# A change to a kernel

A Trainium2 kernel in Tile for eight cores. Each change is traced through the code before it is run; then its result is given, and at the end why.

## The inputs

From the reference program:

~~~python
kernel_name = 'mk_metaformer_d1_conv_nhwc256_r2_977fab'
~~~

The reference program's inputs, by name, type and shape, before any split over the cores:

~~~text
x: bfloat16 [4, 32, 32, 128]
L0_conv_w_offset: bfloat16 [3, 3, 128, 27]
L0_conv_b_offset: bfloat16 [27]
L0_conv_filt: bfloat16 [128, 128, 3, 3]
L0_ffn_gate_w: bfloat16 [128, 8]
L0_ffn_gate_b: bfloat16 [8]
L0_ffn_W1: bfloat16 [8, 128, 256]
L0_ffn_b1: bfloat16 [8, 256]
L0_ffn_W2: bfloat16 [8, 256, 128]
L0_ffn_b2: bfloat16 [8, 128]
~~~

## The kernel

This version passes the check below.

~~~python
import numpy as np
import concourse.bass as bass
from concourse import mybir
F32 = mybir.dt.float32
BF16 = mybir.dt.bfloat16
F16 = mybir.dt.float16
ALU = mybir.AluOpType
ACT = mybir.ActivationFunctionType
CORES = 8
TILES = 4
CHUNKS = 6
E = 8
def input_shard_spec():
    return {"x": (("core_a", "core_b"), None, None, None)}
def kernel(tc, ins, outs):
    nc = tc.nc
    out = outs[0]
    x = ins["x"].rearrange("b h w c -> (b h w) c")
    p = np.arange(128)
    a, w = p // 32, p % 32
    base = np.zeros((128, 27), np.float32)
    base[:, 0:9] = (a + 2)[:, None]
    base[:, 9:18] = w[:, None] + (np.arange(9) % 3)[None, :] - 1
    tie = np.tile(-1e-6 * np.arange(8, dtype=np.float32), (128, 1))
    const_np = np.concatenate(
        [
            np.eye(128, dtype=np.float32),
            base,
            np.tile(np.arange(32, dtype=np.float32), (128, 1)),
            tie,
            a[:, None],
            a[:, None] + 4,
            np.ones((128, 1)),
        ],
        axis=1,
    ).astype(np.float32)
    const_dram = nc.inline_tensor(np.ascontiguousarray(const_np), name="const_tab")
    flags_np = np.full((2, CHUNKS + 1), 1e-6, np.float32)
    flags_np[1, CHUNKS] = 16
    flags_np[0, CHUNKS] = 0
    flags_np[0, 0] = 3e38
    flags_np[1, CHUNKS - 1] = 3e38
    flags_dram = nc.inline_tensor(flags_np, name="flag_tab")
    zeros_dram = nc.inline_tensor(np.zeros((1, 1024), np.float32), name="zero_tab")
    with (
        tc.sbuf_pool(name="cst", bufs=1) as cst,
        tc.sbuf_pool(name="wk", bufs=2) as wk,
        tc.sbuf_pool(name="big", bufs=1) as big,
        tc.psum_pool(name="pA", bufs=1) as pA,
        tc.psum_pool(name="pB", bufs=5) as pB,
        tc.psum_pool(name="pO", bufs=2) as pO,
        tc.manual_schedule(),
    ):
        nc.scalar.preload_act_table(ACT.Gelu)
        pid = nc.sync.partition_id()
        half = pid % 2
        xl = big.tile([128, CHUNKS, 128], BF16, name="xl")
        flags = cst.tile([128, CHUNKS + 1], F32, name="flags")
        cf = cst.tile([128, 198], F32, name="cf")
        woff = cst.tile([128, 9, 27], BF16, name="woff")
        boff = cst.tile([128, 27], BF16, name="boff")
        filt = cst.tile([128, 1152], BF16, name="filt")
        gw = cst.tile([128, 8], BF16, name="gw")
        gbb = cst.tile([128, 8], BF16, name="gbb")
        gwb = cst.tile([128, 8], BF16, name="gwb")
        w1b = cst.tile([128, 8, 256], BF16, name="w1b")
        b2p = cst.tile([128, 128], BF16, name="b2p")
        w1 = cst.tile([128, 8, 256], BF16, name="w1")
        w2 = cst.tile([128, 8, 2, 128], BF16, name="w2")
        warm = cst.tile([128, 512], BF16, name="warm")
        nc.vector.memset(warm[:], 0.5)
        for i in range(15):
            pw = pB.tile([128, 512], F32, name="pw", tag="B")
            nc.tensor.matmul(pw[:], lhsT=warm[:, 0:128], rhs=warm[:], start=True, stop=True)
        nc.scalar.dma_start(out=cf[:], in_=const_dram[:, :])
        nc.sync.dma_start(
            out=xl[:, 1:5, :], in_=x[bass.ds(half * 512, 512), :].rearrange("(j p) c -> p j c", p=128)
        )
        nc.sync.dma_start(
            out=xl[:, 0:6:5, :],
            in_=x[bass.ds(half * 384, 640), :].rearrange("(g p) c -> p g c", p=128)[:, 0:5:4, :],
        )
        nc.sync.dma_start(out=flags[:], in_=flags_dram[bass.ds(half, 1), :].broadcast_to([128, CHUNKS + 1]))
        nc.scalar.dma_start(out=woff[:], in_=ins["L0_conv_w_offset"].rearrange("i j c o -> c (i j) o"))
        nc.scalar.dma_start(
            out=boff[:], in_=ins["L0_conv_b_offset"].rearrange("(a o) -> a o", a=1).broadcast_to([128, 27])
        )
        nc.sync.dma_start(out=filt[:], in_=ins["L0_conv_filt"].rearrange("f c i j -> f (c i j)"))
        nc.sync.dma_start(out=w1[:], in_=ins["L0_ffn_W1"].rearrange("e d h -> d e h"))
        nc.sync.dma_start(
            out=w1b[:],
            in_=ins["L0_ffn_W1"][:, 0:1, :].rearrange("e a h -> a e h").broadcast_to([128, 8, 256]),
        )
        nc.sync.dma_start(out=w1[0:1], in_=ins["L0_ffn_b1"].rearrange("(a e) h -> a e h", a=1))
        nc.sync.dma_start(
            out=w1b[0:1].rearrange("a e h -> a (e h)"), in_=zeros_dram[:, :].bitcast(BF16)
        )
        nc.sync.dma_start(out=gw[:], in_=ins["L0_ffn_gate_w"][:, :])
        nc.sync.dma_start(out=gwb[:], in_=ins["L0_ffn_gate_w"][0:1, :].broadcast_to([128, 8]))
        nc.sync.dma_start(
            out=gbb[:], in_=ins["L0_ffn_gate_b"].rearrange("(a o) -> a o", a=1).broadcast_to([128, 8])
        )
        nc.gpsimd.memset(b2p[:], 0.0)
        nc.sync.dma_start(out=b2p[0:8, :], in_=ins["L0_ffn_b2"][:, :])
        nc.sync.dma_start(out=w2[:], in_=ins["L0_ffn_W2"].rearrange("e (k h) d -> h e k d", k=2))
        ident = cst.tile([128, 128], F16, name="ident")
        identb = cst.tile([128, 128], BF16, name="identb")
        basec = cst.tile([128, 27], F32, name="basec")
        mhalf = cst.tile([128, 8], F32, name="mhalf")
        iota = cf[:, 155:187]
        lo_y, hi_y, ones = cf[:, 195:196], cf[:, 196:197], cf[:, 197:198]
        xT = [big.tile([128, CHUNKS, 4, 32], F16, name=f"xT{i}") for i in range(3)]
        xTr = [v[:].rearrange("c j r w -> c (j r) w") for v in xT]
        Z = [[big.tile([128, 3, 128], F16, name=f"Z{ki}_{j}") for j in range(5)] for ki in range(3)]
        filtT = cst.tile([128, 9, 128], F16, name="filtT")
        offA = big.tile([128, TILES, 27], F32, name="offA")
        off = [offA[:, t] for t in range(TILES)]
        mkA = big.tile([128, TILES, 9], F32, name="mkA")
        okA = big.tile([128, TILES, 9], F32, name="okA")
        tres = [big.tile([128, 2, 128], F32, name=f"tres{q}") for q in range(2)]
        xn2T = [big.tile([128, 2, 128], F16, name=f"xn2T{q}") for q in range(2)]
        xn2s = [big.tile([128, 128], F16, name=f"xn2_{t}") for t in range(TILES)]
        cwp = [big.tile([128, 2, 128], F16, name=f"cwp{q}") for q in range(2)]
        cws = [big.tile([128, 2, 8], F32, name=f"cw{q}") for q in range(2)]
        w1c = cst.tile([128, 8, 256], F16, name="w1c")
        gwc = cst.tile([128, 8], F16, name="gwc")
        gbt = cst.tile([128, 8], F32, name="gbt")
        nc.gpsimd.memset(mhalf[:], -0.5)
        nc.gpsimd.memset(xTr[0][:, :, 0:1], 0.0)
        nc.gpsimd.memset(xTr[2][:, :, 31:32], 0.0)
        nc.vector.tensor_copy(ident[:], cf[:, 0:128])
        nc.gpsimd.tensor_copy(identb[:], cf[:, 0:128])
        nc.gpsimd.tensor_tensor(basec[:], cf[:, 128:155], boff[:], ALU.add)
        GROUPS = [slice(1, 3), slice(3, 5), slice(0, 6, 5)]
        mv = [big.tile([128, 2, 2], F32, name=f"mv{g}") for g in range(3)]
        rs = [big.tile([128, 2], F32, name=f"rs{g}") for g in range(3)]
        nm = [big.tile([128, 2], F32, name=f"nm{g}") for g in range(3)]
        xn = [big.tile([128, 2, 128], F16, name=f"xn{g}") for g in range(3)]
        pxs = [None] * 3
        def ln_stats(g):
            xg = xl[:, GROUPS[g], :]
            st = wk.tile([128, 2, 6], F32, name="st")
            for i in range(2):
                nc.vector.bn_stats(st[:, i, :], xg[:, i, :])
            for i in range(2):
                nc.vector.bn_aggr(mv[g][:, i, :], st[:, i, :])
            if g < 2:
                nc.vector.tensor_scalar_add(rs[g][:], mv[g][:, :, 1], 1e-6)
            else:
                nc.vector.tensor_tensor(rs[g][:], mv[g][:, :, 1], flags[:, 0:6:5], ALU.add)
            nc.gpsimd.tensor_tensor(rs[g][:], rs[g][:], mhalf[:, 0:2], ALU.pow)
        def ln_norm(g):
            xg = xl[:, GROUPS[g], :]
            nc.vector.scalar_tensor_tensor(nm[g][:], mv[g][:, :, 0], -1.0, rs[g][:], ALU.mult, ALU.mult)
            px = pB.tile([128, 2, 4, 32], F16, name="px", tag="B")
            nc.scalar.activation(xn[g][:, 1, :], xg[:, 1, :], ACT.Identity, bias=nm[g][:, 1:2], scale=rs[g][:, 1:2])
            nc.vector.tensor_scalar(xn[g][:, 0, :], xg[:, 0, :], rs[g][:, 0:1], nm[g][:, 0:1], ALU.mult, ALU.add)
            for i in range(2):
                nc.tensor.transpose(px[:, i].rearrange("c r w -> c (r w)"), xn[g][:, i, :], ident[:])
            pxs[g] = px
        def ln_copy(g):
            px, sl = pxs[g], GROUPS[g]
            nc.scalar.copy(xT[1][:, sl], px[:])
            nc.vector.tensor_copy(xT[0][:, sl, :, 1:32], px[:, :, :, 0:31])
            nc.vector.tensor_copy(xT[2][:, sl, :, 0:31], px[:, :, :, 1:32])
        def filt_transposes():
            fv = filt[:].rearrange("f (c k) -> f k c", k=9)
            for g in range(3):
                pt = pB.tile([128, 3, 128], BF16, name="pt", tag="B")
                for k in range(3):
                    nc.tensor.transpose(pt[:, k, :], fv[:, 3 * g + k, :], identb[:])
                eng = nc.scalar.copy if g != 1 else nc.vector.tensor_copy
                eng(filtT[:, 3 * g : 3 * g + 3, :], pt[:])
        def make_off(t):
            po = pO.tile([128, 27], F32, name="po", tag="O")
            for k in range(9):
                ki, kj = divmod(k, 3)
                r = 4 * t + 3 + ki
                nc.tensor.matmul(
                    po[:],
                    lhsT=xTr[kj][:, r : r + 4, :].rearrange("c r w -> c (r w)"),
                    rhs=woff[:, k, :],
                    start=(k == 0),
                    stop=(k == 8),
                )
            nc.vector.tensor_add(off[t], po[:], basec[:])
            nc.scalar.activation(mkA[:, t], off[t][:, 18:27], ACT.Tanh, scale=0.5)
            nc.vector.tensor_scalar(okA[:, t], off[t][:, 0:9], lo_y, None, ALU.is_ge)
            nc.vector.scalar_tensor_tensor(okA[:, t], off[t][:, 0:9], hi_y, okA[:, t], ALU.is_le, ALU.mult)
        def make_z(j, ki):
            pz = pB.tile([128, 3, 128], F32, name="pz", tag="B")
            r = 4 * j + 1 + ki
            nc.tensor.matmul(
                pz[:],
                lhsT=xTr[1][:, r : r + 4, :].rearrange("c r w -> c (r w)"),
                rhs=filtT[:, 3 * ki : 3 * ki + 3, :],
                start=True,
                stop=True,
            )
            nc.scalar.copy(Z[ki][j][:], pz[:])
        hxs, hys, dds, mks = {}, {}, {}, {}
        def hat_dist(t, eng):
            dd = wk.tile([128, 9, 40], F32, name="dd")
            eng.tensor_tensor(
                dd[:, :, 0:32],
                off[t][:, 9:18].unsqueeze(2).to_broadcast([128, 9, 32]),
                iota.unsqueeze(1).to_broadcast([128, 9, 32]),
                ALU.subtract,
            )
            eng.tensor_tensor(
                dd[:, :, 32:40],
                off[t][:, 0:9].unsqueeze(2).to_broadcast([128, 9, 8]),
                iota[:, 0:8].unsqueeze(1).to_broadcast([128, 9, 8]),
                ALU.subtract,
            )
            nc.scalar.activation(dd[:], dd[:], ACT.Abs)
            nc.gpsimd.tensor_scalar(mkA[:, t], mkA[:, t], 0.5, 0.5, ALU.mult, ALU.add)
            mk = wk.tile([128, 9], F32, name="mk")
            nc.gpsimd.tensor_tensor(mk[:], mkA[:, t], okA[:, t], ALU.mult)
            dds[t], mks[t] = dd, mk
        def hat_weights(t):
            hh = wk.tile([128, 9, 40], F16, name="hh")
            nc.vector.tensor_scalar(hh[:], dds[t][:], 1.0, -1.0, ALU.min, ALU.add)
            hy = wk.tile([128, 9, 8, 2], F16, name="hy")
            nc.vector.tensor_tensor(
                hy[:],
                hh[:, :, 32:40].unsqueeze(3).to_broadcast([128, 9, 8, 2]),
                mks[t][:].unsqueeze(2).unsqueeze(3).to_broadcast([128, 9, 8, 2]),
                ALU.mult,
            )
            hxs[t], hys[t] = hh, hy
        SEQ = [1, 0, 2, 3]
        STEPS = [(t, ki) for t in SEQ for ki in range(3)]
        STs, pss, Ss, pcs = {}, {}, {}, {}
        def products(t, ki):
            hh, hy = hxs[t], hys[t]
            ST = wk.tile([128, 3, 8, 16, 2], F16, name="ST", bufs=4)
            for kj in (2, 0, 1):
                k = 3 * ki + kj
                eng = nc.gpsimd if kj == 2 and ki < 2 else nc.vector
                eng.tensor_tensor(
                    ST[:, kj],
                    hy[:, k].unsqueeze(2).to_broadcast([128, 8, 16, 2]),
                    hh[:, k, 0:32].rearrange("p (a b) -> p a b", b=2).unsqueeze(1).to_broadcast([128, 8, 16, 2]),
                    ALU.mult,
                )
            STs[t, ki] = ST
        def transposes(t, ki):
            ps = pB.tile([128, 3, 2, 128], F16, name="ps", tag="B")
            for kj in range(3):
                for ch in range(2):
                    nc.tensor.transpose(
                        ps[:, kj, ch, :],
                        STs[t, ki][:, kj, 4 * ch : 4 * ch + 4].rearrange("p a b c -> p (a b c)"),
                        ident[:],
                    )
            s = wk.tile([128, 3, 2, 128], F16, name="S", bufs=4)
            if ki == 0:
                nc.scalar.copy(s[:], ps[:])
            else:
                nc.vector.tensor_copy(s[:], ps[:])
            Ss[t, ki] = s
        def gather(t, ki):
            if ki == 0:
                pcs[t] = pO.tile([128, 128], F32, name="pc", tag="O")
            for kj in range(3):
                for ch in range(2):
                    nc.tensor.matmul(
                        pcs[t][:],
                        lhsT=Ss[t, ki][:, kj, ch, :],
                        rhs=Z[ki][t + ch][:, kj, :],
                        start=(ki == 0 and kj == 0 and ch == 0),
                        stop=(ki == 2 and kj == 2 and ch == 1),
                    )
        ln2 = {}
        def residual(t):
            q, i = divmod(t, 2)
            nc.vector.tensor_add(tres[q][:, i, :], pcs[t][:], xl[:, 1 + t, :])
        def ln2_stats(t):
            q, i = divmod(t, 2)
            tr = tres[q][:, i, :]
            st2 = wk.tile([128, 6], F32, name="st2")
            mv2 = wk.tile([128, 2], F32, name="mv2")
            nc.vector.bn_stats(st2[:], tr)
            nc.vector.bn_aggr(mv2[:], st2[:])
            rs2 = wk.tile([128, 1], F32, name="rs2")
            nc.vector.tensor_scalar_add(rs2[:], mv2[:, 1:2], 1e-5)
            nc.gpsimd.tensor_tensor(rs2[:], rs2[:], mhalf[:, 0:1], ALU.pow)
            ln2[t] = (mv2, rs2)
        def ln2_norm(t):
            q, i = divmod(t, 2)
            mv2, rs2 = ln2[t]
            nm2 = wk.tile([128, 1], F32, name="nm2")
            nc.vector.scalar_tensor_tensor(nm2[:], mv2[:, 0:1], -1.0, rs2[:], ALU.mult, ALU.mult)
            nc.vector.tensor_scalar(
                xn2s[t][:, 1:128], tres[q][:, i, 1:128], rs2[:], nm2[:], ALU.mult, ALU.add
            )
        def ln2_transpose(t):
            q, i = divmod(t, 2)
            pt2 = pA.tile([128, 128], F16, name="pt2", tag="A")
            nc.tensor.transpose(pt2[:], xn2s[t][:], ident[:])
            nc.scalar.copy(xn2T[q][:, i, :], pt2[:])
        gts = {}
        def gate_a(q):
            pg = pA.tile([128, 2, 8], F32, name="pg", tag="A")
            for i in range(2):
                nc.tensor.matmul(pg[:, i, :], lhsT=xn2T[q][:, i, :], rhs=gwc[:], start=True, stop=True)
            lg = wk.tile([128, 2, 8], F32, name="lg")
            nc.vector.tensor_tensor(lg[:], pg[:], gbt[:].unsqueeze(1).to_broadcast([128, 2, 8]), ALU.add)
            m8 = wk.tile([128, 2, 8], F32, name="m8")
            for i in range(2):
                nc.vector.max(m8[:, i, :], lg[:, i, :])
            z = wk.tile([128, 2, 8], F32, name="z")
            nc.vector.tensor_tensor(z[:], lg[:], m8[:, :, 0:1].to_broadcast([128, 2, 8]), ALU.subtract)
            th = wk.tile([128, 2, 8], F32, name="th")
            nc.scalar.activation(th[:], z[:], ACT.Tanh, scale=0.5)
            gts[q] = (lg, m8, th)
        def gate_b(q):
            lg, m8, th = gts[q]
            den = wk.tile([128, 2, 8], F32, name="den")
            nc.vector.tensor_scalar(den[:], th[:], -1.0, 1.0, ALU.mult, ALU.add)
            nc.vector.reciprocal(den[:], den[:])
            ex = wk.tile([128, 2, 8], F32, name="ex")
            nc.vector.scalar_tensor_tensor(ex[:], th[:], 1.0, den[:], ALU.add, ALU.mult)
            sm = wk.tile([128, 2], F32, name="sm")
            nc.vector.reduce_sum(sm[:], ex[:], axis=mybir.AxisListType.X)
            nc.vector.reciprocal(sm[:], sm[:])
            sel = wk.tile([128, 2, 8], F32, name="sel")
            for i in range(2):
                nc.vector.tensor_scalar(
                    sel[:, i, :], lg[:, i, :], m8[:, i, 1:2], sm[:, i : i + 1], ALU.is_ge, ALU.mult
                )
            nc.vector.tensor_mul(cws[q][:], sel[:], ex[:])
            nc.gpsimd.tensor_copy(cwp[q][:, :, 0:8], cws[q][:])
        def expert_bias(q):
            pct = pA.tile([128, 2, 128], F16, name="pct", tag="A")
            for i in range(2):
                nc.tensor.transpose(pct[:, i, :], cwp[q][:, i, :], ident[:])
            cwT = wk.tile([128, 2, 128], F16, name="cwT")
            nc.vector.tensor_copy(cwT[:], pct[:])
            pb = pA.tile([128, 2, 128], F32, name="pb", tag="A")
            for i in range(2):
                nc.tensor.matmul(pb[:, i, :], lhsT=cwT[:, i, :], rhs=b2p[:], start=True, stop=True)
            nc.vector.tensor_add(tres[q][:], tres[q][:], pb[:])
        hs = {}
        def ffn_up(q, e):
            ph = pB.tile([128, 2, 256], F32, name="ph", tag="B")
            for kc in range(2):
                nc.tensor.matmul(
                    ph[:, kc, :],
                    lhsT=w1c[:, e, 128 * kc : 128 * kc + 128],
                    rhs=xn2T[q][:].rearrange("d t p -> d (t p)"),
                    start=True,
                    stop=True,
                )
            h = wk.tile([128, 2, 256], BF16, name="h", bufs=6)
            nc.scalar.activation(h[:], ph[:], ACT.Gelu)
            hs[q, e] = h
        mines = [big.tile([128, 2, 128], BF16, name=f"mine{q}") for q in range(2)]
        pys = {}
        def ffn_down(q, g):
            py = pO.tile([128, 2, 2, 128], F32, name="py", tag="O")
            for i in range(2):
                for j in range(2):
                    e = 2 * g + j
                    for kc in range(2):
                        nc.tensor.matmul(
                            py[:, i, j, :],
                            lhsT=hs[q, e][:, kc, 128 * i : 128 * i + 128],
                            rhs=w2[:, e, kc, :],
                            start=(kc == 0),
                            stop=(kc == 1),
                        )
            pys[q, g] = py
        def ffn_sum(q, g):
            for i in range(2):
                for j in range(2):
                    e = 2 * g + j
                    acc = tres[q][:, i, :]
                    dst = mines[q][:, i, :] if e == E - 1 else acc
                    nc.vector.scalar_tensor_tensor(
                        dst, pys[q, g][:, i, j, :], cws[q][:, i, e : e + 1], acc, ALU.mult, ALU.add
                    )
        ov = out.rearrange("b h w c -> (b h w) c").rearrange("(r t p) c -> p t r c", r=8, t=TILES, p=128)
        def send(ts, src):
            n = 128 * len(ts)
            every = big.tile([128, CORES, n], BF16, name=f"every{ts[0]}")
            with tc.collective(replica_groups=[list(range(8))], shared_outs=[every[:]], sems=1) as cc:
                (recv,) = cc.sems
                inc = cc.remote_dma_broadcast_einops(
                    every[:], src, remote_sem=recv, repeat="R p f -> S p R f"
                )
                cc.wait_inc(recv, inc, acquire=[every[:]])
            for i, t in enumerate(ts):
                eng = nc.sync if i == 0 else nc.scalar
                eng.dma_start(out=ov[:, t], in_=every[:, :, 128 * i : 128 * i + 128])
        def far_samples():
            bad = big.tile([128, TILES, 9], F32, name="bad")
            nc.vector.tensor_mul(bad[:], mkA[:], okA[:])
            nc.vector.tensor_sub(bad[:], mkA[:], bad[:])
            ya = big.tile([128, TILES, 9], F32, name="ya")
            for t in range(TILES):
                for ki in range(3):
                    nc.vector.tensor_scalar(
                        ya[:, t, 3 * ki : 3 * ki + 3],
                        off[t][:, 3 * ki : 3 * ki + 3],
                        flags[:, CHUNKS : CHUNKS + 1],
                        float(ki - 3 + 4 * t),
                        ALU.add,
                        ALU.add,
                    )
            hxa = big.tile([128, TILES, 9, 32], F16, name="hxa")
            for t in range(TILES):
                dx = wk.tile([128, 9, 32], F32, name="dx")
                nc.vector.tensor_tensor(
                    dx[:],
                    off[t][:, 9:18].unsqueeze(2).to_broadcast([128, 9, 32]),
                    iota.unsqueeze(1).to_broadcast([128, 9, 32]),
                    ALU.subtract,
                )
                nc.scalar.activation(dx[:], dx[:], ACT.Abs)
                nc.vector.tensor_scalar(hxa[:, t], dx[:], 1.0, -1.0, ALU.min, ALU.add)
            with tc.For_i(0, 8) as c:
                xc = wk.tile([128, 128], BF16, name="xc")
                nc.sync.dma_start(out=xc[:], in_=x[bass.ds(c * 128, 128), :])
                stc = wk.tile([128, 6], F32, name="stc")
                mvc = wk.tile([128, 2], F32, name="mvc")
                nc.vector.bn_stats(stc[:], xc[:])
                nc.vector.bn_aggr(mvc[:], stc[:])
                rsc = wk.tile([128, 1], F32, name="rsc")
                nc.vector.tensor_scalar_add(rsc[:], mvc[:, 1:2], 1e-6)
                nc.gpsimd.tensor_tensor(rsc[:], rsc[:], mhalf[:, 0:1], ALU.pow)
                nmc = wk.tile([128, 1], F32, name="nmc")
                nc.vector.scalar_tensor_tensor(nmc[:], mvc[:, 0:1], -1.0, rsc[:], ALU.mult, ALU.mult)
                xnc = wk.tile([128, 128], F16, name="xnc")
                nc.vector.tensor_scalar(xnc[:], xc[:], rsc[:], nmc[:], ALU.mult, ALU.add)
                pxc = pA.tile([128, 128], F16, name="pxc", tag="A")
                nc.tensor.transpose(pxc[:], xnc[:], ident[:])
                xcT = wk.tile([128, 128], F16, name="xcT")
                nc.vector.tensor_copy(xcT[:], pxc[:])
                zc = wk.tile([128, 9, 128], F16, name="zc")
                for ki in range(3):
                    pz = pB.tile([128, 3, 128], F32, name="pzc", tag="B")
                    nc.tensor.matmul(
                        pz[:], lhsT=xcT[:], rhs=filtT[:, 3 * ki : 3 * ki + 3, :], start=True, stop=True
                    )
                    nc.scalar.copy(zc[:, 3 * ki : 3 * ki + 3, :], pz[:])
                for t in range(TILES):
                    dy = wk.tile([128, 9, 4], F32, name="dy")
                    nc.vector.tensor_tensor(
                        dy[:],
                        ya[:, t].unsqueeze(2).to_broadcast([128, 9, 4]),
                        iota[:, 0:4].unsqueeze(1).to_broadcast([128, 9, 4]),
                        ALU.subtract,
                    )
                    nc.scalar.activation(dy[:], dy[:], ACT.Abs)
                    nc.vector.tensor_scalar(dy[:], dy[:], 1.0, -1.0, ALU.min, ALU.add)
                    hyc = wk.tile([128, 9, 4], F16, name="hyc")
                    nc.vector.tensor_tensor(
                        hyc[:], dy[:], bad[:, t].unsqueeze(2).to_broadcast([128, 9, 4]), ALU.mult
                    )
                    pf = pO.tile([128, 128], F32, name="pf", tag="O")
                    for ki in range(3):
                        SF = wk.tile([128, 3, 4, 32], F16, name="SF")
                        for kj in range(3):
                            k = 3 * ki + kj
                            nc.vector.tensor_tensor(
                                SF[:, kj],
                                hyc[:, k].unsqueeze(2).to_broadcast([128, 4, 32]),
                                hxa[:, t, k].unsqueeze(1).to_broadcast([128, 4, 32]),
                                ALU.mult,
                            )
                        psf = pB.tile([128, 3, 128], F16, name="psf", tag="B")
                        for kj in range(3):
                            nc.tensor.transpose(
                                psf[:, kj, :], SF[:, kj].rearrange("p a b -> p (a b)"), ident[:]
                            )
                        sf = wk.tile([128, 3, 128], F16, name="sf")
                        nc.scalar.copy(sf[:], psf[:])
                        for kj in range(3):
                            k = 3 * ki + kj
                            nc.tensor.matmul(
                                pf[:], lhsT=sf[:, kj, :], rhs=zc[:, k, :], start=(k == 0), stop=(k == 8)
                            )
                    tr = tres[t // 2][:, t % 2, :]
                    nc.vector.tensor_add(tr, tr, pf[:])
                nc.vector.tensor_scalar_add(ya[:], ya[:], -4.0)
        ln_stats(0)
        ln_stats(1)
        ln_norm(0)
        ln_copy(0)
        ln_stats(2)
        filt_transposes()
        ln_norm(1)
        ln_copy(1)
        make_off(1)
        hat_dist(1, nc.vector)
        ln_norm(2)
        ln_copy(2)
        for ki in range(3):
            make_z(1, ki)
        hat_weights(1)
        for ki in range(3):
            make_z(2, ki)
        products(1, 0)
        make_off(0)
        def ffn_consts():
            nc.gpsimd.tensor_tensor(gbt[:], cf[:, 187:195], gbb[:], ALU.add)
            nc.gpsimd.tensor_tensor(gwc[:], gw[:], gwb[:], ALU.subtract)
            for t in range(TILES):
                nc.gpsimd.memset(xn2s[t][:, 0:1], 1.0)
            for q in range(2):
                nc.gpsimd.memset(cwp[q][:], 0.0)
        def make_w1c(e, eng):
            eng.tensor_tensor(w1c[:, e, :], w1[:, e, :], w1b[:, e, :], ALU.subtract)
        cnt = cst.tile([128, 1], F32, name="cnt")
        near = cst.tile([1, 1], mybir.dt.int32, name="near")
        def count_near():
            nc.vector.reduce_sum(cnt[:], okA[:].rearrange("p t k -> p (t k)"), axis=mybir.AxisListType.X)
            pn = pA.tile([1, 1], F32, name="pn", tag="A")
            nc.tensor.matmul(pn[:], lhsT=cnt[:], rhs=ones, start=True, stop=True)
            nc.vector.tensor_copy(near[:], pn[:])
        for g, (t, ki) in enumerate(STEPS):
            idx = g // 3
            nxt = SEQ[idx + 1] if idx < 3 else None
            prv = SEQ[idx - 1] if idx else None
            if g + 1 < len(STEPS):
                products(*STEPS[g + 1])
            transposes(t, ki)
            if g:
                gather(*STEPS[g - 1])
            zj = {0: 0, 1: 3, 2: 4}.get(idx)
            if zj is not None:
                make_z(zj, ki)
            if ki == 0:
                if nxt is not None:
                    hat_dist(nxt, nc.gpsimd)
                if prv is not None:
                    residual(prv)
                    ln2_stats(prv)
            if ki == 1:
                if nxt is not None:
                    hat_weights(nxt)
                if prv is not None:
                    ln2_norm(prv)
                    ln2_transpose(prv)
            if g == 0:
                make_off(2)
            if g == 1:
                make_off(3)
            if g == 2:
                ffn_consts()
                count_near()
            if idx in (1, 2):
                for e in {0: (0, 1), 1: (2, 3), 2: ()}[ki] if idx == 1 else {0: (4, 5), 1: (6, 7), 2: ()}[ki]:
                    make_w1c(e, nc.gpsimd if e % 2 else nc.vector)
            if g == 9:
                gate_a(0)
            if g == 10:
                gate_b(0)
        gather(*STEPS[-1])
        residual(3)
        inside = nc.values_load(near[:], min_val=0, max_val=128 * 9 * TILES)
        with tc.If(inside < 128 * 9 * TILES):
            far_samples()
            for t in (0, 1, 2):
                ln2_stats(t)
                ln2_norm(t)
                ln2_transpose(t)
            gate_a(0)
            gate_b(0)
        ln2_stats(3)
        ffn_up(0, 0)
        ffn_up(0, 1)
        expert_bias(0)
        ln2_norm(3)
        ln2_transpose(3)
        for q in range(2):
            for g in range(4):
                for e in (2 * g + 2, 2 * g + 3):
                    if e < E:
                        ffn_up(q, e)
                    elif q == 0:
                        ffn_up(1, e - E)
                if q == 0 and g == 0:
                    gate_a(1)
                ffn_down(q, g)
                ffn_sum(q, g)
                if q == 0 and g == 0:
                    gate_b(1)
                if q == 0 and g == 2:
                    expert_bias(1)
            if q == 0:
                send([0, 1], mines[0][:].rearrange("p t d -> p (t d)"))
        for i in range(2):
            send([2 + i], mines[1][:, i, :])
~~~

## The check

Each version is built for the chip and then run in the instruction-level simulator with its race detector on. The run must end, and the outputs must be finite and agree with the reference within bounds. A version can fail by a data race, a semaphore race, a deadlock, NaN or inf, wrong values, a read of memory that it has not written, or a refusal by the build. The simulator fills memory that was never written with NaN and refuses most reads of bytes that still belong to an earlier tile. Tile gives a tile its slot at its first write; tiles of one tag take their slots in the order in which the code first writes them, while other ready work may be reordered; a deadlock over slots is found when the kernel is built. The race detector takes semaphore waits and drains, with what follows from them, as order. Queue order serves between TensorE's matmuls and transposes, except in the row-tile case below; on another engine it does not order a compute instruction's write after an earlier compute instruction's read, whatever the distance. It also counts as data races, when nothing orders them, two engines on one PSUM bank and 32-partition quadrant, reads included; two matmuls from different row tiles of one tiling mode into one bank and quadrant; and two Pool instructions in which different Q7 cores both read or both write the same 16 partitions, the cores being counted from each operand's start partition. A wait on an engine's compute instruction covers its earlier compute instructions. Most reads of SBUF or PSUM bytes last written under another tensor's name are refused, padding included.

## Change 1, to the kernel above

~~~diff
--- before.py
+++ after.py
@@ -69,7 +69,7 @@
         w2 = cst.tile([128, 8, 2, 128], BF16, name="w2")
         warm = cst.tile([128, 512], BF16, name="warm")
         nc.vector.memset(warm[:], 0.5)
-        for i in range(15):
+        for i in range(16):
             pw = pB.tile([128, 512], F32, name="pw", tag="B")
             nc.tensor.matmul(pw[:], lhsT=warm[:, 0:128], rhs=warm[:], start=True, stop=True)
         nc.scalar.dma_start(out=cf[:], in_=const_dram[:, :])
@@ -86,10 +86,10 @@
             out=boff[:], in_=ins["L0_conv_b_offset"].rearrange("(a o) -> a o", a=1).broadcast_to([128, 27])
         )
         nc.sync.dma_start(out=filt[:], in_=ins["L0_conv_filt"].rearrange("f c i j -> f (c i j)"))
-        nc.sync.dma_start(out=w1[:], in_=ins["L0_ffn_W1"].rearrange("e d h -> d e h"))
+        nc.sync.dma_start(out=w1[1:128], in_=ins["L0_ffn_W1"][:, 1:128, :].rearrange("e d h -> d e h"))
         nc.sync.dma_start(
-            out=w1b[:],
-            in_=ins["L0_ffn_W1"][:, 0:1, :].rearrange("e a h -> a e h").broadcast_to([128, 8, 256]),
+            out=w1b[1:128],
+            in_=ins["L0_ffn_W1"][:, 0:1, :].rearrange("e a h -> a e h").broadcast_to([127, 8, 256]),
         )
         nc.sync.dma_start(out=w1[0:1], in_=ins["L0_ffn_b1"].rearrange("(a e) h -> a e h", a=1))
         nc.sync.dma_start(
@@ -149,28 +149,31 @@
             else:
                 nc.vector.tensor_tensor(rs[g][:], mv[g][:, :, 1], flags[:, 0:6:5], ALU.add)
             nc.gpsimd.tensor_tensor(rs[g][:], rs[g][:], mhalf[:, 0:2], ALU.pow)
-        def ln_norm(g):
+        def ln_norm(g, eng):
             xg = xl[:, GROUPS[g], :]
             nc.vector.scalar_tensor_tensor(nm[g][:], mv[g][:, :, 0], -1.0, rs[g][:], ALU.mult, ALU.mult)
             px = pB.tile([128, 2, 4, 32], F16, name="px", tag="B")
-            nc.scalar.activation(xn[g][:, 1, :], xg[:, 1, :], ACT.Identity, bias=nm[g][:, 1:2], scale=rs[g][:, 1:2])
-            nc.vector.tensor_scalar(xn[g][:, 0, :], xg[:, 0, :], rs[g][:, 0:1], nm[g][:, 0:1], ALU.mult, ALU.add)
+            for i in range(2):
+                sc, bi = rs[g][:, i : i + 1], nm[g][:, i : i + 1]
+                if eng is nc.scalar and i == 1:
+                    nc.scalar.activation(xn[g][:, i, :], xg[:, i, :], ACT.Identity, bias=bi, scale=sc)
+                else:
+                    nc.vector.tensor_scalar(xn[g][:, i, :], xg[:, i, :], sc, bi, ALU.mult, ALU.add)
             for i in range(2):
                 nc.tensor.transpose(px[:, i].rearrange("c r w -> c (r w)"), xn[g][:, i, :], ident[:])
             pxs[g] = px
-        def ln_copy(g):
+        def ln_copy(g, copy):
             px, sl = pxs[g], GROUPS[g]
-            nc.scalar.copy(xT[1][:, sl], px[:])
-            nc.vector.tensor_copy(xT[0][:, sl, :, 1:32], px[:, :, :, 0:31])
-            nc.vector.tensor_copy(xT[2][:, sl, :, 0:31], px[:, :, :, 1:32])
+            copy(xT[0][:, sl, :, 1:32], px[:, :, :, 0:31])
+            copy(xT[1][:, sl], px[:])
+            copy(xT[2][:, sl, :, 0:31], px[:, :, :, 1:32])
         def filt_transposes():
             fv = filt[:].rearrange("f (c k) -> f k c", k=9)
             for g in range(3):
                 pt = pB.tile([128, 3, 128], BF16, name="pt", tag="B")
                 for k in range(3):
                     nc.tensor.transpose(pt[:, k, :], fv[:, 3 * g + k, :], identb[:])
-                eng = nc.scalar.copy if g != 1 else nc.vector.tensor_copy
-                eng(filtT[:, 3 * g : 3 * g + 3, :], pt[:])
+                nc.scalar.copy(filtT[:, 3 * g : 3 * g + 3, :], pt[:])
         def make_off(t):
             po = pO.tile([128, 27], F32, name="po", tag="O")
             for k in range(9):
@@ -185,6 +188,7 @@
                 )
             nc.vector.tensor_add(off[t], po[:], basec[:])
             nc.scalar.activation(mkA[:, t], off[t][:, 18:27], ACT.Tanh, scale=0.5)
+        def near_mask(t):
             nc.vector.tensor_scalar(okA[:, t], off[t][:, 0:9], lo_y, None, ALU.is_ge)
             nc.vector.scalar_tensor_tensor(okA[:, t], off[t][:, 0:9], hi_y, okA[:, t], ALU.is_le, ALU.mult)
         def make_z(j, ki):
@@ -198,46 +202,47 @@
                 stop=True,
             )
             nc.scalar.copy(Z[ki][j][:], pz[:])
-        hxs, hys, dds, mks = {}, {}, {}, {}
-        def hat_dist(t, eng):
-            dd = wk.tile([128, 9, 40], F32, name="dd")
+        SEQ = [1, 0, 2, 3]
+        SLOT = {t: i % 2 for i, t in enumerate(SEQ)}
+        dds = [big.tile([128, 9, 40], F32, name=f"dd{i}") for i in range(2)]
+        mks = [big.tile([128, 9], F32, name=f"mk{i}") for i in range(2)]
+        hhs = [big.tile([128, 9, 40], F16, name=f"hh{i}") for i in range(2)]
+        hys = [big.tile([128, 9, 8, 2], F16, name=f"hy{i}") for i in range(2)]
+        def hat_dist(t, eng, ks=slice(0, 9)):
+            dd, n = dds[SLOT[t]][:, ks], ks.stop - ks.start
             eng.tensor_tensor(
                 dd[:, :, 0:32],
-                off[t][:, 9:18].unsqueeze(2).to_broadcast([128, 9, 32]),
-                iota.unsqueeze(1).to_broadcast([128, 9, 32]),
+                off[t][:, 9:18][:, ks].unsqueeze(2).to_broadcast([128, n, 32]),
+                iota.unsqueeze(1).to_broadcast([128, n, 32]),
                 ALU.subtract,
             )
             eng.tensor_tensor(
                 dd[:, :, 32:40],
-                off[t][:, 0:9].unsqueeze(2).to_broadcast([128, 9, 8]),
-                iota[:, 0:8].unsqueeze(1).to_broadcast([128, 9, 8]),
+                off[t][:, 0:9][:, ks].unsqueeze(2).to_broadcast([128, n, 8]),
+                iota[:, 0:8].unsqueeze(1).to_broadcast([128, n, 8]),
                 ALU.subtract,
             )
-            nc.scalar.activation(dd[:], dd[:], ACT.Abs)
+            nc.scalar.activation(dd, dd, ACT.Abs)
+        def hat_mask(t):
             nc.gpsimd.tensor_scalar(mkA[:, t], mkA[:, t], 0.5, 0.5, ALU.mult, ALU.add)
-            mk = wk.tile([128, 9], F32, name="mk")
-            nc.gpsimd.tensor_tensor(mk[:], mkA[:, t], okA[:, t], ALU.mult)
-            dds[t], mks[t] = dd, mk
-        def hat_weights(t):
-            hh = wk.tile([128, 9, 40], F16, name="hh")
-            nc.vector.tensor_scalar(hh[:], dds[t][:], 1.0, -1.0, ALU.min, ALU.add)
-            hy = wk.tile([128, 9, 8, 2], F16, name="hy")
+            nc.gpsimd.tensor_tensor(mks[SLOT[t]][:], mkA[:, t], okA[:, t], ALU.mult)
+        def hat_weights(t, ks=slice(0, 9)):
+            hh, hy, n = hhs[SLOT[t]][:, ks], hys[SLOT[t]][:, ks], ks.stop - ks.start
+            nc.vector.tensor_scalar(hh, dds[SLOT[t]][:, ks], 1.0, -1.0, ALU.min, ALU.add)
             nc.vector.tensor_tensor(
-                hy[:],
-                hh[:, :, 32:40].unsqueeze(3).to_broadcast([128, 9, 8, 2]),
-                mks[t][:].unsqueeze(2).unsqueeze(3).to_broadcast([128, 9, 8, 2]),
+                hy,
+                hh[:, :, 32:40].unsqueeze(3).to_broadcast([128, n, 8, 2]),
+                mks[SLOT[t]][:, ks].unsqueeze(2).unsqueeze(3).to_broadcast([128, n, 8, 2]),
                 ALU.mult,
             )
-            hxs[t], hys[t] = hh, hy
-        SEQ = [1, 0, 2, 3]
         STEPS = [(t, ki) for t in SEQ for ki in range(3)]
         STs, pss, Ss, pcs = {}, {}, {}, {}
         def products(t, ki):
-            hh, hy = hxs[t], hys[t]
+            hh, hy = hhs[SLOT[t]], hys[SLOT[t]]
             ST = wk.tile([128, 3, 8, 16, 2], F16, name="ST", bufs=4)
             for kj in (2, 0, 1):
                 k = 3 * ki + kj
-                eng = nc.gpsimd if kj == 2 and ki < 2 else nc.vector
+                eng = nc.gpsimd if kj == 2 and ki < 2 and (t, ki) != STEPS[0] else nc.vector
                 eng.tensor_tensor(
                     ST[:, kj],
                     hy[:, k].unsqueeze(2).to_broadcast([128, 8, 16, 2]),
@@ -300,23 +305,22 @@
             pt2 = pA.tile([128, 128], F16, name="pt2", tag="A")
             nc.tensor.transpose(pt2[:], xn2s[t][:], ident[:])
             nc.scalar.copy(xn2T[q][:, i, :], pt2[:])
-        gts = {}
+        lgs = [big.tile([128, 2, 8], F32, name=f"lg{q}") for q in range(2)]
+        m8s = [big.tile([128, 2, 8], F32, name=f"m8{q}") for q in range(2)]
+        ths = [big.tile([128, 2, 8], F32, name=f"th{q}") for q in range(2)]
         def gate_a(q):
             pg = pA.tile([128, 2, 8], F32, name="pg", tag="A")
             for i in range(2):
                 nc.tensor.matmul(pg[:, i, :], lhsT=xn2T[q][:, i, :], rhs=gwc[:], start=True, stop=True)
-            lg = wk.tile([128, 2, 8], F32, name="lg")
+            lg, m8, th = lgs[q], m8s[q], ths[q]
             nc.vector.tensor_tensor(lg[:], pg[:], gbt[:].unsqueeze(1).to_broadcast([128, 2, 8]), ALU.add)
-            m8 = wk.tile([128, 2, 8], F32, name="m8")
             for i in range(2):
                 nc.vector.max(m8[:, i, :], lg[:, i, :])
             z = wk.tile([128, 2, 8], F32, name="z")
             nc.vector.tensor_tensor(z[:], lg[:], m8[:, :, 0:1].to_broadcast([128, 2, 8]), ALU.subtract)
-            th = wk.tile([128, 2, 8], F32, name="th")
             nc.scalar.activation(th[:], z[:], ACT.Tanh, scale=0.5)
-            gts[q] = (lg, m8, th)
         def gate_b(q):
-            lg, m8, th = gts[q]
+            lg, m8, th = lgs[q], m8s[q], ths[q]
             den = wk.tile([128, 2, 8], F32, name="den")
             nc.vector.tensor_scalar(den[:], th[:], -1.0, 1.0, ALU.mult, ALU.add)
             nc.vector.reciprocal(den[:], den[:])
@@ -373,8 +377,8 @@
                         )
             pys[q, g] = py
         def ffn_sum(q, g):
-            for i in range(2):
-                for j in range(2):
+            for j in range(2):
+                for i in range(2):
                     e = 2 * g + j
                     acc = tres[q][:, i, :]
                     dst = mines[q][:, i, :] if e == E - 1 else acc
@@ -392,8 +396,7 @@
                 )
                 cc.wait_inc(recv, inc, acquire=[every[:]])
             for i, t in enumerate(ts):
-                eng = nc.sync if i == 0 else nc.scalar
-                eng.dma_start(out=ov[:, t], in_=every[:, :, 128 * i : 128 * i + 128])
+                nc.sync.dma_start(out=ov[:, t], in_=every[:, :, 128 * i : 128 * i + 128])
         def far_samples():
             bad = big.tile([128, TILES, 9], F32, name="bad")
             nc.vector.tensor_mul(bad[:], mkA[:], okA[:])
@@ -487,23 +490,27 @@
                 nc.vector.tensor_scalar_add(ya[:], ya[:], -4.0)
         ln_stats(0)
         ln_stats(1)
-        ln_norm(0)
-        ln_copy(0)
+        filt_transposes()
+        ln_norm(0, nc.scalar)
+        ln_copy(0, nc.scalar.copy)
         ln_stats(2)
-        filt_transposes()
-        ln_norm(1)
-        ln_copy(1)
+        ln_norm(1, nc.vector)
+        ln_copy(1, nc.vector.tensor_copy)
+        ln_norm(2, nc.scalar)
         make_off(1)
-        hat_dist(1, nc.vector)
-        ln_norm(2)
-        ln_copy(2)
+        hat_dist(1, nc.vector, slice(0, 3))
+        near_mask(1)
+        hat_mask(1)
+        hat_weights(1, slice(0, 3))
+        products(1, 0)
+        hat_dist(1, nc.vector, slice(3, 9))
+        ln_copy(2, nc.scalar.copy)
         for ki in range(3):
             make_z(1, ki)
-        hat_weights(1)
-        for ki in range(3):
             make_z(2, ki)
-        products(1, 0)
+        hat_weights(1, slice(3, 9))
         make_off(0)
+        near_mask(0)
         def ffn_consts():
             nc.gpsimd.tensor_tensor(gbt[:], cf[:, 187:195], gbb[:], ALU.add)
             nc.gpsimd.tensor_tensor(gwc[:], gw[:], gwb[:], ALU.subtract)
@@ -532,32 +539,29 @@
             zj = {0: 0, 1: 3, 2: 4}.get(idx)
             if zj is not None:
                 make_z(zj, ki)
-            if ki == 0:
-                if nxt is not None:
+            if nxt is not None:
+                if ki == 0:
                     hat_dist(nxt, nc.gpsimd)
-                if prv is not None:
+                    hat_mask(nxt)
+                if ki == 1:
+                    hat_weights(nxt)
+            if prv is not None:
+                if ki == 1:
                     residual(prv)
                     ln2_stats(prv)
-            if ki == 1:
-                if nxt is not None:
-                    hat_weights(nxt)
-                if prv is not None:
+                if ki == 2:
                     ln2_norm(prv)
                     ln2_transpose(prv)
-            if g == 0:
-                make_off(2)
-            if g == 1:
-                make_off(3)
+            if g < 2:
+                make_off(2 + g)
+                near_mask(2 + g)
             if g == 2:
                 ffn_consts()
                 count_near()
-            if idx in (1, 2):
-                for e in {0: (0, 1), 1: (2, 3), 2: ()}[ki] if idx == 1 else {0: (4, 5), 1: (6, 7), 2: ()}[ki]:
-                    make_w1c(e, nc.gpsimd if e % 2 else nc.vector)
-            if g == 9:
+            if 1 <= g <= 8:
+                make_w1c(g - 1, nc.vector)
+            if g == 10:
                 gate_a(0)
-            if g == 10:
-                gate_b(0)
         gather(*STEPS[-1])
         residual(3)
         inside = nc.values_load(near[:], min_val=0, max_val=128 * 9 * TILES)
@@ -568,11 +572,10 @@
                 ln2_norm(t)
                 ln2_transpose(t)
             gate_a(0)
-            gate_b(0)
         ln2_stats(3)
         ffn_up(0, 0)
         ffn_up(0, 1)
-        expert_bias(0)
+        gate_b(0)
         ln2_norm(3)
         ln2_transpose(3)
         for q in range(2):
@@ -582,14 +585,14 @@
                         ffn_up(q, e)
                     elif q == 0:
                         ffn_up(1, e - E)
-                if q == 0 and g == 0:
-                    gate_a(1)
                 ffn_down(q, g)
                 ffn_sum(q, g)
-                if q == 0 and g == 0:
+                if g == 0:
+                    expert_bias(q)
+                if q == 0 and g == 1:
+                    gate_a(1)
+                if q == 0 and g == 2:
                     gate_b(1)
-                if q == 0 and g == 2:
-                    expert_bias(1)
             if q == 0:
                 send([0, 1], mines[0][:].rearrange("p t d -> p (t d)"))
         for i in range(2):
~~~

### Trace

1. Hunks in order.
 - Warm-up: 15 to 16 `pw` tiles, tag B (5 banks).
 - `w1`, `w1b` loads narrowed to partitions 1..127, source rows 1:128 and a 127-way broadcast.
 - `ln_norm(g, eng)`, `ln_copy(g, copy)`: engine choice; `px` (tag B), `xn`, `xT`. `filt_transposes`: all copies on ScalarE.
 - `near_mask(t)` split from `make_off`; writes `okA`.
 - `dds`, `mks`, `hhs`, `hys`: two named tiles each in `big`, chosen by `SLOT`; `hat_dist`, `hat_weights` take `ks`; new `hat_mask`.
 - `products`: STEPS[0] entirely on VectorE.
 - `lgs`, `m8s`, `ths` become persistent; `gts` goes.
 - `ffn_sum` loops swapped; output DMAs all on sync.
 - Startup order; main-loop order (`residual` at ki 1, `ln2_norm` at ki 2, `make_w1c` per g, `gate_a(0)` at g=10); `gate_b(0)` after the If; `expert_bias`, `gate_a(1)`, `gate_b(1)` moved.

2. Does narrowing leave a byte of `w1` or `w1b` unwritten? `w1[1:128]` and `w1[0:1]` (b1) cover 0..127. `w1b[1:128]` comes from the broadcast; `w1b[0:1]` from `zeros_dram`, 1024 fp32 = 2048 bf16 = 8*256. Source `[:, 1:128, :]` rearranged is [127, 8, 256], equal to the destination; [1,8,256] broadcast to [127,8,256] matches as well. The Trainium skill states 127 partitions put an HWDGE DMA on one engine, with a 65,535 descriptor limit; 127*8 = 1016 runs plus one is far below. It also states that a DMA counts only as landed at the full semaphore, and the halves are now disjoint, so no overlap order is needed between them.

3. Tag B at startup. First writes: 16 `pw`, `pt`×3, `px0`, `px1`, `px2`, then `pz` (1,0),(2,0),(1,1),... Can a slot never free? The `pt` copies stand first on ScalarE and need only `filt` and `identb`, which GpSimd copies earlier. `px0` is freed by three ScalarE copies, `px1` by three VectorE copies. `px2` takes a slot of an earlier `pw` or `pt`; the fifth `pz` and later wait at most for `px2` and earlier `pz` copies. `ln_copy(2)` sits on ScalarE after `Tanh` of tile 1 and two `Abs`; these need `off[1]`, from `make_off(1)`, which on PE follows the `px2` transposes, which need `ln_norm(2)`, earlier on both queues. Nothing there needs a `pz`. No cycle.

4. Does `make_off(1)` read `xT` before it is written? r = 7, 8, 9 for ki 0..2, each four rows, so rows 7..12, chunks 1, 2, 3: groups 0 and 1, copied before it. `make_z(1)` and `make_z(2)` read rows 5..10 and 9..14, chunks 1..3. `make_off(0)` reads rows 3..8, chunk 0 included, after `ln_copy(2)`. Edge columns come from the two GpSimd memsets, which are unchanged; `xT[0]` 1:32 and `xT[2]` 0:31 complete them. ScalarE reading fp16 PSUM at `1:32` starts 2 bytes in: the PSUM page allows reads at a multiple of the element size, and the destination is SBUF.

5. `ln_norm` operands: `sc`, `bi` are [128,1] fp32, legal as activation scale/bias and as tensor_scalar pointers. For `nc.vector` both halves go to VectorE. Should `eng is nc.scalar` evaluate false, VectorE computes the same value. `nm` is written just above. Closed.

6. Split weights. `hat_dist(1, nc.vector, slice(0,3))` has n = 3: `off[t][:, 9:18][:, ks]` is [128,3], broadcasts [128,3,32] and [128,3,8] match `dd[:, :, 0:32]` and `dd[:, :, 32:40]`. `near_mask(1)` then `hat_mask(1)` write `mks[0]` whole before `hat_weights(1, 0:3)`. `products(1,0)` uses k = 0, 1, 2 only, all written. `hat_dist` and `hat_weights` with 3:9 (n = 6) precede `products(1,1)`, issued at g=0 with k = 3..5. No unwritten read.

7. Slot reuse: SLOT is {1:0, 0:1, 2:0, 3:1}. Does tile 2 overwrite tile 1's weights too early? At g=3 `hat_dist(2)` writes `dds[0]`, last read by `hat_weights(1)` before the loop. At g=4 `hat_weights(2)` writes `hhs[0]`, `hys[0]`; the last reader `products(1,2)` was issued at g=1. `products(2,0)` comes at g=5. For tile 3: `hat_weights(3)` at g=7, last reader of slot 1 `products(0,2)` at g=4, next reader `products(3,0)` at g=8. Tile 0: `hat_dist(0)` at g=0, weights at g=1, `products(0,0)` at g=2. Are these write-after-reads, some by GpSimd products, ordered? They name one tile, so the framework's access history records them and makes the waits; the read is earlier in code in each case.

8. Masks: `near_mask(0)` precedes g=0's `hat_mask(0)`; `near_mask(2)` at g=0 precedes `hat_mask(2)` at g=3; `near_mask(3)` at g=1 precedes g=6. `count_near` at g=2 sums all four okA tiles, all written by g=1. `far_samples` reads `mkA` after the last scaling at g=6. Each mkA tile is scaled once.

9. Tag O, two banks, with `residual` delayed by a step. First writes: po1, po0, po2 (g=0), pc1 and po3 (g=1), pc0 (g=4), pc2 (g=7), pc3 (g=10). Does pc0 need the slot of pc1, whose reader `residual(1)` now comes after pc0's first write? At g=4 po3 has been read by `tensor_add` at g=1, so pc0 takes that slot while pc1 holds the other. pc2 at g=7 takes pc1's slot, freed by `residual(1)` at g=4; pc0 is freed at g=7 after pc2 begins. pc3 at g=10 takes pc0's. `residual(2)` at g=10 and `residual(3)` free both before `pf` or `py`. At g=4 `gather(1,2)` was issued at g=3, so the sum is whole. Two slots suffice, exactly.

10. Tag A, one bank: pn (g=2), pt2 for tile 1 (g=5), tile 0 (g=8), pg (g=10), pt2 for tile 2 (g=11), then pt2 for tile 3, pct, pb, pg, pct, pb. Each is read by a copy, add or convert before the next is written. `gate_a(0)` at g=10 needs both halves of `xn2T[0]`, written at g=5 and g=8, and `gwc`, `gbt` from g=2. `cwT` frees pct without needing pb.

11. The If. `gate_b(0)` now reads `lgs[0]`, `m8s[0]`, `ths[0]` after it. If the block is skipped, g=10 filled them; if taken, the inner `gate_a(0)` rewrites the same tiles from the refreshed `xn2T[0]`. Persistent names make both paths feed one read. `ln2[3]` is set after the block.

12. Tail. `ffn_up` needs `w1c`: e = g-1 for g 1..8 gives 0..7, complete. `ffn_sum(0,0)` reads `cws[0]` from `gate_b(0)`. `expert_bias(0)` at g=0 adds to `tres[0]` before g=3 makes `mines`. `gate_a(1)` at q=0, g=1 follows `ln2_transpose(3)`; `gate_b(1)` at g=2; `expert_bias(1)` at q=1, g=0, before its g=3. With j outermost, e=6 updates `acc` before e=7 reads it into `mines`. `cwp` columns beyond 8 were zeroed at g=2. The sums differ in order only.

13. h bufs=6: (0,0) to (0,3) live before the first `ffn_down`, then two freed and two added per trip; peak 4. Both output DMAs on sync read `every` after `wait_inc` and write separate `ov[:, t]`.

14. Weighing: no step produced a fault. The riskiest new access is reuse of `hhs`/`hys` slot 0 at g=4, closed by `products(1,2)` issued at g=1 on the same tracked tile; the tightest count is tag O, closed by po3's early release. The forecast is a pass.

Verdict before the run: it passes the check (chance of passing: 88 in 100).

### Result

The version passed the check.

## Why change 1 passed

A near version read memory that it had not written, or went out of bounds:

~~~text
concourse.bass_interp.WorkerFailure: Worker process crashed during simulation: 1 (exit code 1), 2 (exit code 1), 3 (exit code 1), 4 (exit code 1), 5 (exit code 1), 6 (exit code 1), 7 (exit code 1), 8 (exit code 1)
Worker 1 raised RuntimeError: Attempt to read data for sbuf tensor okA_206 (id: 45) accessed memory that's uninitialized
(The other workers' errors are in this exception's `raised`, and on stderr.)
~~~

From that version to this one (the hunks that bear on the fault; 2 others are left out):

~~~diff
--- before.py
+++ after.py
@@ -222,21 +224,20 @@
             )
             nc.scalar.activation(dd, dd, ACT.Abs)
-            if ks.start == 0:
-                nc.gpsimd.tensor_scalar(mkA[:, t], mkA[:, t], 0.5, 0.5, ALU.mult, ALU.add)
-                nc.gpsimd.tensor_tensor(mk[:], mkA[:, t], okA[:, t], ALU.mult)
+        def hat_mask(t):
+            nc.gpsimd.tensor_scalar(mkA[:, t], mkA[:, t], 0.5, 0.5, ALU.mult, ALU.add)
+            nc.gpsimd.tensor_tensor(mks[SLOT[t]][:], mkA[:, t], okA[:, t], ALU.mult)
         def hat_weights(t, ks=slice(0, 9)):
-            hh, hy, n = hhs[t % 2][:, ks], hys[t % 2][:, ks], ks.stop - ks.start
-            nc.vector.tensor_scalar(hh, dds[t % 2][:, ks], 1.0, -1.0, ALU.min, ALU.add)
+            hh, hy, n = hhs[SLOT[t]][:, ks], hys[SLOT[t]][:, ks], ks.stop - ks.start
+            nc.vector.tensor_scalar(hh, dds[SLOT[t]][:, ks], 1.0, -1.0, ALU.min, ALU.add)
             nc.vector.tensor_tensor(
                 hy,
                 hh[:, :, 32:40].unsqueeze(3).to_broadcast([128, n, 8, 2]),
-                mks[t % 2][:, ks].unsqueeze(2).unsqueeze(3).to_broadcast([128, n, 8, 2]),
+                mks[SLOT[t]][:, ks].unsqueeze(2).unsqueeze(3).to_broadcast([128, n, 8, 2]),
                 ALU.mult,
             )
-        SEQ = [1, 0, 2, 3]
         STEPS = [(t, ki) for t in SEQ for ki in range(3)]
         STs, pss, Ss, pcs = {}, {}, {}, {}
         def products(t, ki):
-            hh, hy = hhs[t % 2], hys[t % 2]
+            hh, hy = hhs[SLOT[t]], hys[SLOT[t]]
             ST = wk.tile([128, 3, 8, 16, 2], F16, name="ST", bufs=4)
             for kj in (2, 0, 1):
@@ -305,21 +306,20 @@
             nc.tensor.transpose(pt2[:], xn2s[t][:], ident[:])
             nc.scalar.copy(xn2T[q][:, i, :], pt2[:])
-        gts = {}
+        lgs = [big.tile([128, 2, 8], F32, name=f"lg{q}") for q in range(2)]
+        m8s = [big.tile([128, 2, 8], F32, name=f"m8{q}") for q in range(2)]
+        ths = [big.tile([128, 2, 8], F32, name=f"th{q}") for q in range(2)]
         def gate_a(q):
             pg = pA.tile([128, 2, 8], F32, name="pg", tag="A")
             for i in range(2):
                 nc.tensor.matmul(pg[:, i, :], lhsT=xn2T[q][:, i, :], rhs=gwc[:], start=True, stop=True)
-            lg = wk.tile([128, 2, 8], F32, name="lg")
+            lg, m8, th = lgs[q], m8s[q], ths[q]
             nc.vector.tensor_tensor(lg[:], pg[:], gbt[:].unsqueeze(1).to_broadcast([128, 2, 8]), ALU.add)
-            m8 = wk.tile([128, 2, 8], F32, name="m8")
             for i in range(2):
                 nc.vector.max(m8[:, i, :], lg[:, i, :])
             z = wk.tile([128, 2, 8], F32, name="z")
             nc.vector.tensor_tensor(z[:], lg[:], m8[:, :, 0:1].to_broadcast([128, 2, 8]), ALU.subtract)
-            th = wk.tile([128, 2, 8], F32, name="th")
             nc.scalar.activation(th[:], z[:], ACT.Tanh, scale=0.5)
-            gts[q] = (lg, m8, th)
         def gate_b(q):
-            lg, m8, th = gts[q]
+            lg, m8, th = lgs[q], m8s[q], ths[q]
             den = wk.tile([128, 2, 8], F32, name="den")
             nc.vector.tensor_scalar(den[:], th[:], -1.0, 1.0, ALU.mult, ALU.add)
@@ -501,4 +501,5 @@
         hat_dist(1, nc.vector, slice(0, 3))
         near_mask(1)
+        hat_mask(1)
         hat_weights(1, slice(0, 3))
         products(1, 0)
@@ -542,4 +543,5 @@
                 if ki == 0:
                     hat_dist(nxt, nc.gpsimd)
+                    hat_mask(nxt)
                 if ki == 1:
                     hat_weights(nxt)
~~~

The delicate place is the mask of the first tile. `make_off` no longer writes `okA`; `near_mask(t)` does, and `mks` is the product of `mkA` and `okA`. At startup the printed order is `hat_dist(1, nc.vector, slice(0, 3))`, `near_mask(1)`, `hat_mask(1)`, `hat_weights(1, slice(0, 3))`. The line that keeps it right is `hat_mask(1)`, placed after `near_mask(1)`.

In the near version that product sat inside `hat_dist`, under `if ks.start == 0`. The call with `slice(0, 3)` therefore read `okA[:, 1]` before `near_mask(1)` had written it. The message names exactly that tensor: `okA_206`, "uninitialized". No earlier line writes `okA`, so the framework has no producer to wait for. The rule comes from the check: a version can fail by a read of memory that it has not written.

Inside the loop `hat_mask(nxt)` is safe too: `near_mask(0)` stands before the loop, and `near_mask(2 + g)` runs at g = 0 and 1, ahead of the mask calls at g = 3 and 6.

A second risk is `gate_b(0)` after the If. The named `lgs`, `m8s` and `ths` give both paths one set of tiles. With `gts`, tracing the arm rebound the Python entry to the arm's tiles, which a skipped arm likely leaves unwritten (not run: the first fault stopped that version).

On a chip. No chip run of this version is shown, and a pass in the simulator leaves that open.

The trace in hindsight. The forecast was right. Step 6 decided it, with step 8: `near_mask(1)` then `hat_mask(1)` before `hat_weights(1, slice(0, 3))`, and every `okA` tile written by g = 1. Step 11 closed the join after the If.

The recounted numbers hold: tag O at g = 4, 7 and 10, slot reuse at g = 4 and 7, and a peak of four `h` tiles.

The pass settles the tag B and tag O counts when the kernel is built, and in the simulator the slot reuse through `SLOT`.

To carry over. When a mask computation is split out of a helper and another helper consumes it, check for the first tile, outside the loop, that the producing call stands before the consuming one. When a consumer moves past an If, check that both paths write the tile object it reads.
